# A change to a kernel

A Trainium2 kernel in raw Bass. Each change is traced through the code before it is run; then its result is given, and at the end why.

## The inputs

The reference program's inputs, by name, type and shape:

~~~text
x: float32 [4, 64, 64, 256]
L0_conv_kernel: float32 [3, 3, 256, 256]
L0_conv_bias: float32 [256]
L0_conv_offset_kernel: float32 [3, 3, 256, 27]
L0_conv_offset_bias: float32 [27]
L0_ffn_router_w: float32 [8, 256]
L0_ffn_w1: float32 [8, 256, 256]
L0_ffn_b1: float32 [8, 256]
L0_ffn_w2: float32 [8, 256, 256]
L0_ffn_b2: float32 [8, 256]
~~~

## The kernel

This version passes the check below.

~~~python
import concourse.bass as bass
from concourse import mybir
from contextlib import ExitStack
BATCH, H, W, C = 4, 64, 64, 256
P = 128
KC = C // P
TAPS, CORNERS = 9, 4
NOFF = 3 * TAPS
NE = 8
TILES = H * W // P
BT = 4
BLOCKS = TILES // BT
SUPERS = BATCH * BLOCKS
PAD = H + 1
XR = 4
PAIRS = 2 * TAPS
UNITS = 2 * PAIRS
RING = 12
GROUPS = UNITS // RING
GP = RING // 2
BILS = 3
LAG = 2
ACCS = NE * BT
SETUP = 9
ROUTE = 1 + 2 * BT + 2 + 5
MATH = 18
SUM_SLOT, NORM_SLOT, TURN_SLOT, LOGIT_SLOT, TOP_SLOT, MIX_SLOT = 2, 3, 4, 5, 5, 6
POW_SLOT, START_SLOT = 8, 11
ACT_LAG = 1
L1_SLOT = [5 + 2 * e for e in range(NE)]
L2_SLOT = [6 + 2 * e for e in range(NE)]
ACC_SLOT = [7 + 2 * e for e in range(NE)]
def lin(i, a, c):
    return i * a + c
def metaformer_kernel(nc, x, wc, bias_rows, low_row, woff, offbias, rwt, w1, b1, w2, ident_c, grid_c, sel_c, iota_c, out):
    fp32, f32r = mybir.dt.float32, mybir.dt.float32r
    i32, u32 = mybir.dt.int32, mybir.dt.uint32
    ALU, ACT = mybir.AluOpType, mybir.ActivationFunctionType
    table = nc.dram_tensor("corner_table", [BATCH * PAD * PAD, CORNERS * C], fp32, kind="Internal").ap()
    table_v = table.rearrange("(b y x) (q c) -> b y x q c", y=PAD, x=PAD, q=CORNERS)
    x_blocks = x.rearrange("b (n r) w c -> (b n) (r w) c", r=2 * BT).rearrange("n (t p) c -> n p t c", p=P)
    out_blocks = out.rearrange("b (n r) w c -> (b n) (r w) c", r=2 * BT).rearrange("n (t p) c -> n p t c", p=P)
    ctx = ExitStack()
    with ctx:
        def sb(name, shape, dt=fp32):
            return ctx.enter_context(nc.sbuf_tensor(name, shape, dt))
        def sem(name):
            return ctx.enter_context(nc.semaphore(name))
        wc_hi, wc_lo = sb("wc_hi", [P, TAPS * KC * C], f32r), sb("wc_lo", [P, TAPS * KC * C], f32r)
        w1_hi, w1_lo = sb("w1_hi", [P, NE * KC * C], f32r), sb("w1_lo", [P, NE * KC * C], f32r)
        w2_sb = sb("w2_sb", [P, NE * KC * C])
        rw_hi, rw_lo = sb("rw_hi", [P, KC, NE], f32r), sb("rw_lo", [P, KC, NE], f32r)
        biases, ones_r = sb("biases", [P, 3, C], f32r), sb("ones_r", [P, P], f32r)
        b1_sb, low = sb("b1_sb", [P, NE, KC]), sb("low", [P, 1])
        ident, iota8 = sb("ident", [P, P]), sb("iota8", [P, NE])
        sel, offb = sb("sel", [P, NOFF + 1]), sb("offb", [P, NOFF])
        wall = sb("wall", [P, CORNERS, (SUPERS + 1) * UNITS])
        rows = sb("rows", [P, (SUPERS + 1) * UNITS], i32)
        bt_hi, bt_lo = sb("bt_hi", [P, 2, 4 * P], f32r), sb("bt_lo", [P, 2, 4 * P], f32r)
        ut_hi, ut_lo = sb("ut_hi", [P, KC, BT * P], f32r), sb("ut_lo", [P, KC, BT * P], f32r)
        stats, mv = sb("stats", [P, BT, 6]), sb("mv", [P, BT, 2])
        veps, rstd, mhalf = sb("veps", [P, BT]), sb("rstd", [P, BT]), sb("mhalf", [P, BT])
        imgrow = sb("imgrow", [P, 1])
        rows_st, w_st = sb("rows_st", [P, UNITS], i32), sb("w_st", [P, CORNERS, UNITS])
        logit, top8, topi = sb("logit", [P, BT, NE]), sb("top8", [P, BT, 8]), sb("topi", [P, BT, 8], u32)
        topf, gap, tnh = sb("topf", [P, BT, 2]), sb("gap", [P, BT]), sb("tnh", [P, BT])
        tw, hot, comb = sb("tw", [P, BT, 2]), sb("hot", [P, BT, 2, NE]), sb("comb", [P, BT, NE])
        grid = sb("grid", [P, TILES, 18])
        PART, XB, OFFS, TMP, MSK = (3 * H * W, XR * BT * C, TILES * NOFF, TILES * 18, TILES * 9)
        b_words = RING * CORNERS * C + BILS * 2 * C + 3 * BT * C + 2 * KC * BT * P
        a_words = PART + XB + OFFS + 3 * TMP + MSK
        arena = sb("arena", [P, max(a_words, b_words)])
        at_word = [0]
        def carve(n):
            at_word[0] += n
            return arena[:, at_word[0] - n:at_word[0]]
        part = carve(PART).rearrange("p (g r) -> p g r", g=3)
        xb = [carve(BT * C).rearrange("p (t c) -> p t c", c=C) for _ in range(XR)]
        off = carve(OFFS).rearrange("p (t o) -> p t o", o=NOFF)
        g = carve(TMP).rearrange("p (t o) -> p t o", o=18)
        t1 = carve(TMP).rearrange("p (t o) -> p t o", o=18)
        gf = carve(TMP).rearrange("p (t o) -> p t o", o=18)
        msk = carve(MSK).rearrange("p (t o) -> p t o", o=9)
        woff_words = KC * 3 * P
        stage_woff = arena[:, PART + XB + OFFS:PART + XB + OFFS + woff_words]
        stage_rw = arena[:, PART + XB + OFFS + woff_words:PART + XB + OFFS + woff_words + KC * NE]
        stage_bias = xb[2].rearrange("p t c -> p (t c)")[:, 0:3 * C]
        stage_bias_hi = biases[:, :, :].rearrange("p n c -> p (n c)")
        at_word[0] = 0
        ring = [carve(CORNERS * C) for _ in range(RING)]
        bil = [carve(2 * C).rearrange("p (t c) -> p t c", c=C) for _ in range(BILS)]
        tok = carve(BT * C).rearrange("p (t c) -> p t c", c=C)
        nrm = carve(BT * C).rearrange("p (t c) -> p t c", c=C)
        acc = carve(BT * C).rearrange("p (t c) -> p t c", c=C)
        hid = [carve(KC * BT * P).rearrange("p (k n) -> p k n", k=KC) for _ in range(2)]
        psum = ctx.enter_context(nc.psum_tensor("psum", [P, 8, 512], fp32))
        woff_hi = bt_hi[:, :, :].rearrange("p a b -> p (a b)")[:, 0:woff_words].rearrange("p (k g m) -> p k g m", k=KC, g=3)
        woff_lo = bt_lo[:, :, :].rearrange("p a b -> p (a b)")[:, 0:woff_words].rearrange("p (k g m) -> p k g m", k=KC, g=3)
        wc_stage = wall[:, :, :].rearrange("p q n -> p (q n)")[:, 0:TAPS * KC * C]
        s_const, s_wc, s_w1, s_w2 = sem("s_const"), sem("s_wc"), sem("s_w1"), sem("s_w2")
        s_zero, s_border, s_setup, s_split = sem("s_zero"), sem("s_border"), sem("s_setup"), sem("s_split")
        s_part0, s_fence, s_half = sem("s_part0"), sem("s_fence"), sem("s_half")
        a_x = [sem(f"a_x{r}") for r in range(XR)]
        a_tab = [sem(f"a_tab{r}") for r in range(XR)]
        a_bst, a_agg, a_eps, a_rstd, a_xn = (sem(n) for n in ("a_bst", "a_agg", "a_eps", "a_rstd", "a_xn"))
        a_tr, a_hi, a_lo, a_part = (sem(n) for n in ("a_tr", "a_hi", "a_lo", "a_part"))
        a_evs, a_evv, a_off, a_offev, a_sig, a_math = (sem(n) for n in ("a_evs", "a_evv", "a_off", "a_offev", "a_sig", "a_math"))
        g_ready = [sem(f"g_ready{r}") for r in range(RING)]
        staged, first_corner, stt, tr, hi_done, lo_done, conv_done = (
            sem(n) for n in ("staged", "first_corner", "stt", "tr", "hi_done", "lo_done", "conv_done"))
        xres, t_done, bst, agg, eps_done, rstd_done, u_done, acc0 = (
            sem(n) for n in ("xres", "t_done", "bst", "agg", "eps_done", "rstd_done", "u_done", "acc0"))
        tu, uthi, utlo, lg, route, tanh_done = (sem(n) for n in ("tu", "uthi", "utlo", "lg", "route", "tanh_done"))
        l1, gelu, l2, acc_done, out_done = (sem(n) for n in ("l1", "gelu", "l2", "acc_done", "out_done"))
        def at(eng, s, value):
            if isinstance(value, int) and value <= 0:
                return
            eng.wait_ge(s, value)
        def at_alone(eng, s, value):
            if isinstance(value, int):
                return at(eng, s, value)
            eng.wait_ge(s, value)
            eng.sem_inc(s_fence, 1)
        def one(a, i):
            if isinstance(i, int):
                return a[i]
            rest = " ".join("abcd"[:len(a.shape) - 2])
            return a[bass.ds(i, 1)].rearrange(f"o p {rest} -> (o p) {rest}")
        def step_items(b, j, lag):
            if isinstance(b, int):
                n = BLOCKS * b + j - lag
                return None if n < 0 or n >= SUPERS else (n // BLOCKS, n % BLOCKS)
            return (b, j - lag) if j >= lag else (b - 1, j - lag + BLOCKS)
        def stage_a(eng, body):
            for j in range(BLOCKS):
                body(0, j)
            with eng.Fori(1, BATCH) as b:
                for j in range(BLOCKS):
                    body(b, j)
            for j in range(4):
                body(BATCH, j)
        def stage_bc(eng, body):
            body(0)
            body(1)
            with eng.Fori(2, SUPERS) as s:
                body(s)
            body(SUPERS)
            body(SUPERS + 1)
        def has_conv(s):
            return not isinstance(s, int) or s < SUPERS
        def has_moe(s):
            return not isinstance(s, int) or 1 <= s <= SUPERS
        def experts(s, p, slots):
            return ([(e, s - 1) for e in range(NE) if slots[e] == p and has_moe(s)]
                    + [(e, s - 2) for e in range(NE) if slots[e] == p + PAIRS and not (isinstance(s, int) and s < 2)])
        def has_pair(s, p):
            return has_conv(s) if p >= 0 else has_conv(s - 1) and has_moe(s)
        def off_tiles(j):
            return (max(0, BT * j - 1), BT * j + 3 if j < BLOCKS - 1 else TILES)
        def evacuate(eng, n, gi, dx, done):
            bb, jj = n
            dy, sx = gi - 1, dx - 1
            row = 2 * BT * jj - dy
            first, last = max(row, 0), min(row + 2 * BT, H)
            lo_c, hi_c = max(0, sx), W + min(0, sx)
            src = psum[32 * dx:32 * dx + 32, 2 + gi, :].rearrange("p (r w) -> p r w", w=W)[:, first - row:last - row, lo_c:hi_c]
            dst = part[32 * dx:32 * dx + 32, gi, :].rearrange("p (r w) -> p r w", w=W)[:, first:last, lo_c - sx:hi_c - sx]
            if isinstance(bb, int) and bb == 0 and jj == 0:
                eng.wait_ge(s_part0, 1)
            if jj == 0:
                at(eng, a_off, lin(bb, BLOCKS, 0))
            at(eng, a_part, lin(bb, 3 * BLOCKS, 3 * jj + gi + 1))
            if eng is nc.scalar:
                eng.activation(dst, src, ACT.Copy).then_inc(done, 1)
            else:
                eng.tensor_copy(dst, src).then_inc(done, 1)
        block = ctx.enter_context(nc.Block())
        @block.sync
        def _(sp):
            for dst, src in ((ident[:], ident_c), (grid[:], grid_c), (sel[:], sel_c), (iota8[:], iota_c),
                             (stage_woff, woff), (offb[:], offbias.partition_broadcast(P)),
                             (stage_rw, rwt), (stage_bias, bias_rows), (low[:], low_row), (b1_sb[:], b1)):
                sp.dma_start(dst, src).then_inc(s_const, 16)
            def body(b, j):
                if (n := step_items(b, j, 0)) is not None:
                    bb, jj = n
                    r = jj % XR
                    at_alone(sp, a_tab[r], lin(bb, 128 * BLOCKS // XR, 128 * (jj // XR)))
                    if isinstance(b, int) and b == 0 and j == 2:
                        sp.wait_ge(s_setup, SETUP)
                    if isinstance(b, int) and b == 0 and j == XR - 1:
                        sp.wait_ge(s_border, 16 * 6 * BATCH)
                    at_alone(sp, a_tr, lin(bb, BLOCKS, jj - XR + 1))
                    sp.dma_start(xb[r], one(x_blocks, lin(bb, BLOCKS, jj))).then_inc(a_x[r], 16)
                    if isinstance(b, int) and b == 0 and j == 1:
                        sp.dma_start(w2_sb[:], w1).then_inc(s_w1, 16)
                        sp.dma_start(wc_stage, wc).then_inc(s_wc, 16)
                if (n := step_items(b, j, 2)) is not None:
                    bb, jj = n
                    r = jj % XR
                    at_alone(sp, a_xn, lin(bb, BT * BLOCKS, BT * (jj + 1)))
                    for q in range(CORNERS):
                        for half in range(2):
                            y0 = 2 * BT * jj + half + 1 - q // 2
                            x0 = 1 - q % 2
                            dst = one(table_v, bb)[y0:y0 + 2 * BT - 1:2, x0:x0 + W, q, :].rearrange("t x c -> x t c")
                            sp.dma_start(dst, xb[r][half * W:(half + 1) * W, :, :]).then_inc(a_tab[r], 16)
            stage_a(sp, body)
            sp.wait_ge(s_split, 16)
            sp.dma_start(w2_sb[:], w2).then_inc(s_w2, 16)
            def body(s):
                if not (isinstance(s, int) and s < 2):
                    at_alone(sp, acc_done, lin(s, ACCS, -ACCS))
                    sp.dma_start(one(out_blocks, s - 2), acc).then_inc(out_done, 16)
                if has_conv(s):
                    if isinstance(s, int) and s == 0:
                        sp.wait_ge(a_math, BATCH * MATH)
                        for r in range(XR):
                            sp.wait_ge(a_tab[r], 128 * SUPERS // XR)
                        sp.dma_start(tok, x_blocks[0]).then_inc(xres, 16)
                    else:
                        at_alone(sp, acc0, s)
                        sp.dma_start(tok, one(x_blocks, s)).then_inc(xres, 16)
            stage_bc(sp, body)
            sp.wait_ge(out_done, 16 * SUPERS)
        @block.gpsimd
        def _(pool):
            pool.memset(mhalf[:], -0.5).then_inc(s_half, 1)
            pool.memset(part[:, :, :], 0.0).then_inc(s_part0, 1)
            def split(hi, lo, src, n, k, parts):
                c = n // parts
                sl = slice(k * c, (k + 1) * c)
                pool.tensor_copy(hi[:, sl], src[:, sl]).then_inc(s_split, 1)
                pool.wait_ge(s_split, 2 * pieces[0] + 1)
                pool.tensor_tensor(out=lo[:, sl], in0=src[:, sl], in1=hi[:, sl].bitcast(fp32), op=ALU.subtract).then_inc(s_split, 1)
                pieces[0] += 1
            pieces = [0]
            def body(b, j):
                if (n := step_items(b, j, 0)) is not None:
                    bb, jj = n
                    at(pool, a_eps, lin(bb, BLOCKS, jj + 1))
                    pool.tensor_tensor(out=rstd[:], in0=veps[:], in1=mhalf[:], op=ALU.pow).then_inc(a_rstd, 1)
                if isinstance(b, int) and b == 0:
                    if j < 4:
                        pool.wait_ge(s_w1, 16)
                        split(w1_hi, w1_lo, w2_sb, NE * KC * C, j, 4)
                    else:
                        pool.wait_ge(s_wc, 16)
                        split(wc_hi, wc_lo, wc_stage, TAPS * KC * C, j - 4, 4)
            pool.wait_ge(s_half, 1)
            stage_a(pool, body)
            pool.wait_ge(s_border, 16 * 6 * BATCH)
            for r in range(XR):
                pool.wait_ge(a_tab[r], 128 * SUPERS // XR)
            def body(s):
                for p in range(PAIRS):
                    if has_conv(s):
                        at_alone(pool, stt, lin(s, 6 * PAIRS, 6 * (p - GP) + 6))
                        if p % GP == 0:
                            at_alone(pool, staged, lin(s, 2 * GROUPS, 2 * (p // GP) + 2))
                        for u in (2 * p, 2 * p + 1):
                            pool.indirect_dma_start(
                                ring[u % RING], None, table,
                                bass.IndirectOffsetOnAxis(ap=rows_st[:, u:u + 1], axis=0)).then_inc(g_ready[u % RING], 16)
                    if has_moe(s):
                        if p == POW_SLOT:
                            at(pool, eps_done, s)
                            pool.tensor_tensor(out=rstd[:], in0=veps[:], in1=mhalf[:], op=ALU.pow).then_inc(rstd_done, 1)
                        if p == START_SLOT:
                            at_alone(pool, u_done, lin(s, BT, 0))
                            at(pool, out_done, lin(s, 16, -16))
                            pool.tensor_tensor(out=acc, in0=tok, in1=nrm, op=ALU.add).then_inc(acc0, 1)
            stage_bc(pool, body)
        @block.scalar
        def _(act):
            act.wait_ge(s_zero, 1)
            z = xb[XR - 1].rearrange("p t c -> p (t c)")
            for b in range(BATCH):
                act.dma_start(table_v[b, 0, :, 0:2, :].rearrange("x q c -> x (q c)"), z[0:PAD, 0:2 * C]).then_inc(s_border, 16)
                act.dma_start(table_v[b, PAD - 1, :, 2:4, :].rearrange("x q c -> x (q c)"), z[0:PAD, 0:2 * C]).then_inc(s_border, 16)
                for x0, q, y0 in ((0, 0, 1), (0, 2, 0), (PAD - 1, 1, 1), (PAD - 1, 3, 0)):
                    act.dma_start(table_v[b, y0:y0 + H, x0, q, :], z[0:H, 0:C]).then_inc(s_border, 16)
            def body(b, j):
                if (n := step_items(b, j, 1)) is not None:
                    bb, jj = n
                    for k in range(KC):
                        at(act, a_tr, lin(bb, BLOCKS, jj + 1))
                        at(act, a_part, lin(bb, 3 * BLOCKS, 3 * jj))
                        act.activation(ut_hi[:, k, :], psum[:, k, :], ACT.Copy).then_inc(a_hi, 1)
                if (n := step_items(b, j, 2)) is not None:
                    for gi, dx in ((0, 0), (0, 1), (1, 0), (1, 1), (2, 0)):
                        evacuate(act, n, gi, dx, a_evs)
                if j == 3 and not (isinstance(b, int) and b == 0):
                    at(act, a_offev, lin(b, BLOCKS, 0))
                    act.activation(msk, off[:, :, 18:27], ACT.Sigmoid).then_inc(a_sig, 1)
            stage_a(act, body)
            def body(s):
                for p in range(PAIRS):
                    if has_conv(s):
                        for t in range(2):
                            u = 2 * p + t
                            if u % RING == 0:
                                at(act, staged, lin(s, 2 * GROUPS, 2 * (u // RING) + 2))
                            if t == 0:
                                at(act, tr, lin(s, PAIRS, p - BILS + 1))
                            at(act, g_ready[u % RING], lin(s, 16 * GROUPS, 16 * (u // RING) + 16))
                            act.activation(bil[p % BILS][:, t, :], ring[u % RING][:, 0:C], ACT.Copy,
                                           scale=w_st[:, 0, u:u + 1]).then_inc(first_corner, 1)
                    q = p - LAG - ACT_LAG
                    if has_pair(s, q):
                        at(act, tr, lin(s, PAIRS, q + 1))
                        at(act, conv_done, lin(s, PAIRS, q - 1))
                        act.activation(bt_hi[:, q % 2, :], psum[:, 2 + q % 2, :], ACT.Copy).then_inc(hi_done, 1)
                    if has_moe(s):
                        if p == TURN_SLOT + ACT_LAG:
                            for k in range(KC):
                                at(act, tu, s * 1)
                                act.activation(ut_hi[:, k, :], psum[:, 4 + k, :], ACT.Copy).then_inc(uthi, 1)
                        if p == TOP_SLOT + ACT_LAG:
                            at(act, route, lin(s, ROUTE, 2 * BT + 3 - ROUTE))
                            act.activation(tnh[:], gap[:], ACT.Tanh, scale=0.5).then_inc(tanh_done, 1)
                    for e, m in experts(s, p, [slot + ACT_LAG for slot in L1_SLOT]):
                        for mm in range(KC):
                            at(act, l1, lin(m, 2 * NE, 2 * e + mm + 1))
                            at(act, l2, lin(m, 2 * NE, 2 * (e - 1)))
                            act.activation(hid[e % 2][:, mm, :], psum[:, 4 + mm, :], ACT.Gelu,
                                           bias=b1_sb[:, e, mm:mm + 1]).then_inc(gelu, 1)
            stage_bc(act, body)
        @block.vector
        def _(dve):
            dve.memset(xb[XR - 1], 0.0).then_inc(s_zero, 1)
            dve.memset(imgrow[:], 0.0).then_inc(s_setup, 1)
            dve.memset(rows[:, SUPERS * UNITS:], 0).then_inc(s_setup, 1)
            dve.wait_ge(s_const, 160)
            whf = woff_hi.rearrange("p k g m -> p (k g m)")
            wlf = woff_lo.rearrange("p k g m -> p (k g m)")
            dve.tensor_copy(whf, stage_woff).then_inc(s_setup, 1)
            rhf, rlf = (w[:].rearrange("p k e -> p (k e)") for w in (rw_hi, rw_lo))
            bf = biases[:].rearrange("p n c -> p (n c)")
            dve.tensor_copy(rhf, stage_rw).then_inc(s_setup, 1)
            dve.tensor_copy(bf, stage_bias).then_inc(s_setup, 1)
            dve.tensor_scalar(ones_r[:], ident[:], 0.0, 1.0, ALU.mult, ALU.add).then_inc(s_setup, 1)
            dve.wait_ge(s_setup, 6)
            dve.tensor_tensor(wlf, stage_woff, whf.bitcast(fp32), ALU.subtract).then_inc(s_setup, 1)
            dve.tensor_tensor(rlf, stage_rw, rhf.bitcast(fp32), ALU.subtract).then_inc(s_setup, 1)
            dve.scalar_tensor_tensor(out=bf, in0=bf.bitcast(fp32), scalar=low[:, 0:1], in1=stage_bias,
                                     op0=ALU.mult, op1=ALU.add).then_inc(s_setup, 1)
            dve.wait_ge(s_setup, SETUP)
            def norm_stats(src, ready, base, names):
                i, off_n = base
                s_b, s_a, s_e = names
                for t in range(BT):
                    if ready is not None:
                        at(dve, *ready)
                    dve.bn_stats(out=stats[:, t, :], in_=src[:, t, :]).then_inc(s_b, 1)
                for t in range(BT):
                    at_alone(dve, s_b, lin(i, BT * off_n[0], BT * off_n[1] + t + 1))
                    dve.bn_aggr(out=mv[:, t, :], in_=stats[:, t, :]).then_inc(s_a, 1)
                at(dve, s_a, lin(i, BT * off_n[0], BT * off_n[1] + BT))
            def image_math(bi):
                k = [0]
                def link(ins):
                    k[0] += 1
                    ins.then_inc(a_math, 1)
                    dve.wait_ge(a_math, lin(bi, MATH, k[0]))
                at(dve, a_offev, lin(bi, BLOCKS, BLOCKS))
                link(dve.tensor_tensor(g, off[:, :, 0:18], grid[:], ALU.add))
                link(dve.tensor_scalar(g, g, 0.0, float(PAD), ALU.max, ALU.min))
                link(dve.tensor_copy(t1.bitcast(i32), g))
                link(dve.tensor_copy(gf, t1.bitcast(i32)))
                link(dve.tensor_tensor(t1, gf, g, ALU.is_gt))
                link(dve.tensor_tensor(gf, gf, t1, ALU.subtract))
                link(dve.tensor_scalar(gf, gf, float(PAD - 1), None, ALU.min))
                link(dve.tensor_tensor(g, g, gf, ALU.subtract))
                link(dve.tensor_scalar(t1, g, -1.0, 1.0, ALU.mult, ALU.add))
                dve.wait_ge(a_sig, lin(bi, 1, 1))
                link(dve.tensor_tensor(g[:, :, 0:9], g[:, :, 0:9], msk, ALU.mult))
                link(dve.tensor_tensor(t1[:, :, 0:9], t1[:, :, 0:9], msk, ALU.mult))
                if isinstance(bi, int):
                    dve.wait_ge(s_split, 16)
                def by_unit(a):
                    return a.rearrange("p (h k t) -> p h k t", k=TAPS, t=2)
                def taps(a):
                    return a.rearrange("p (h t) k -> p h k t", t=2)
                cols = slice(bi * TILES * TAPS, (bi + 1) * TILES * TAPS) if isinstance(bi, int) else bass.ds(bi * (TILES * TAPS), TILES * TAPS)
                ys, xs = (t1[:, :, 0:9], g[:, :, 0:9]), (t1[:, :, 9:18], g[:, :, 9:18])
                for q in range(CORNERS):
                    link(dve.tensor_tensor(by_unit(wall[:, q, cols]), taps(ys[q // 2]), taps(xs[q % 2]), ALU.mult))
                link(dve.scalar_tensor_tensor(out=gf[:, :, 0:9], in0=gf[:, :, 0:9], scalar=float(PAD),
                                              in1=gf[:, :, 9:18], op0=ALU.mult, op1=ALU.add))
                link(dve.tensor_scalar(by_unit(rows[:, cols]), taps(gf[:, :, 0:9]), imgrow[:, 0:1], None, ALU.add))
                link(dve.tensor_scalar(imgrow[:], imgrow[:], float(PAD * PAD), None, ALU.add))
                assert k[0] == MATH
            def body(b, j):
                if (n := step_items(b, j, 0)) is not None:
                    bb, jj = n
                    r = jj % XR
                    norm_stats(xb[r], (a_x[r], lin(bb, 16 * BLOCKS // XR, 16 * (jj // XR) + 16)),
                               (bb, (BLOCKS, jj)), (a_bst, a_agg, a_eps))
                    dve.tensor_scalar(veps[:], mv[:, :, 1], 1e-6, None, ALU.add).then_inc(a_eps, 1)
                if (n := step_items(b, j, 1)) is not None:
                    bb, jj = n
                    for k in range(KC):
                        at(dve, a_hi, lin(bb, KC * BLOCKS, KC * jj + k + 1))
                        dve.tensor_tensor(ut_lo[:, k, :], psum[:, k, :], ut_hi[:, k, :].bitcast(fp32), ALU.subtract).then_inc(a_lo, 1)
                if (n := step_items(b, j, 2)) is not None:
                    for gi, dx in ((0, 2), (1, 2), (2, 1), (2, 2)):
                        evacuate(dve, n, gi, dx, a_evv)
                if (n := step_items(b, j, 4)) is not None:
                    bb, jj = n
                    t0, tn = off_tiles(jj)
                    at(dve, a_off, lin(bb, BLOCKS, jj + 1))
                    src = psum[:, 5 + jj % 2, 0:(tn - t0) * (NOFF + 1)].rearrange("p (t o) -> p t o", o=NOFF + 1)[:, :, 0:NOFF]
                    dve.tensor_tensor(off[:, t0:tn, :], src, offb[:, :].unsqueeze(1).to_broadcast([P, tn - t0, NOFF]), ALU.add).then_inc(a_offev, 1)
                if j == 3 and not (isinstance(b, int) and b == 0):
                    image_math(b - 1)
                if (n := step_items(b, j, 0)) is not None:
                    bb, jj = n
                    r = jj % XR
                    for t in range(BT):
                        at(dve, a_rstd, lin(bb, BLOCKS, jj + 1))
                        dve.tensor_scalar(xb[r][:, t, :], xb[r][:, t, :], mv[:, t, 0:1], rstd[:, t:t + 1],
                                          ALU.subtract, ALU.mult).then_inc(a_xn, 1)
            stage_a(dve, body)
            dve.memset(wall[:, :, SUPERS * UNITS:], 0.0).then_inc(a_math, 1)
            dve.wait_ge(a_math, BATCH * MATH + 1)
            def stage_group(s, gr):
                n0 = lin(s, UNITS, gr * RING)
                cols = slice(n0, n0 + RING) if isinstance(s, int) else bass.ds(n0, RING)
                u = slice(gr * RING, (gr + 1) * RING)
                dve.tensor_copy(rows_st[:, u], rows[:, cols]).then_inc(staged, 1)
                dve.tensor_copy(w_st[:, :, u], wall[:, :, cols]).then_inc(staged, 1)
            def moe_step(s, p):
                m = s - 1
                if p == SUM_SLOT:
                    norm_stats(tok, (t_done, lin(s, 2, 0)), (m, (1, 0)), (bst, agg, eps_done))
                    dve.tensor_scalar(veps[:], mv[:, :, 1], 1e-5, None, ALU.add).then_inc(eps_done, 1)
                if p == NORM_SLOT:
                    for t in range(BT):
                        at(dve, rstd_done, s * 1)
                        dve.tensor_scalar(nrm[:, t, :], tok[:, t, :], mv[:, t, 0:1], rstd[:, t:t + 1],
                                          ALU.subtract, ALU.mult).then_inc(u_done, 1)
                if p == TURN_SLOT:
                    for k in range(KC):
                        at(dve, uthi, lin(m, KC, k + 1))
                        dve.tensor_tensor(ut_lo[:, k, :], psum[:, 4 + k, :], ut_hi[:, k, :].bitcast(fp32), ALU.subtract).then_inc(utlo, 1)
                if p == TOP_SLOT:
                    at(dve, lg, s * 1)
                    dve.tensor_copy(logit[:].rearrange("p t e -> p (t e)"), psum[:, 6, 0:BT * NE]).then_inc(route, 1)
                    at_alone(dve, route, lin(m, ROUTE, 1))
                    for t in range(BT):
                        dve.max(out=top8[:, t, :], in_=logit[:, t, :]).then_inc(route, 1)
                    at_alone(dve, route, lin(m, ROUTE, BT + 1))
                    for t in range(BT):
                        dve.max_index(out=topi[:, t, :], in_max=top8[:, t, :], in_values=logit[:, t, :]).then_inc(route, 1)
                    dve.tensor_tensor(gap[:], top8[:, :, 0], top8[:, :, 1], ALU.subtract).then_inc(route, 1)
                    at(dve, route, lin(m, ROUTE, 2 * BT + 1))
                    dve.tensor_copy(topf[:], topi[:, :, 0:2]).then_inc(route, 1)
                if p == MIX_SLOT:
                    at(dve, tanh_done, s * 1)
                    dve.tensor_scalar(tw[:, :, 0], tnh[:], 0.5, 0.5, ALU.mult, ALU.add).then_inc(route, 1)
                    dve.tensor_scalar(tw[:, :, 1], tnh[:], -0.5, 0.5, ALU.mult, ALU.add).then_inc(route, 1)
                    at(dve, route, lin(m, ROUTE, 2 * BT + 3))
                    dve.tensor_tensor(hot[:], iota8[:].unsqueeze(1).unsqueeze(1).to_broadcast([P, BT, 2, NE]),
                                      topf[:].unsqueeze(3).to_broadcast([P, BT, 2, NE]), ALU.is_equal).then_inc(route, 1)
                    at(dve, route, lin(m, ROUTE, 2 * BT + 6))
                    dve.tensor_tensor(hot[:], hot[:], tw[:].unsqueeze(3).to_broadcast([P, BT, 2, NE]), ALU.mult).then_inc(route, 1)
                    at(dve, route, lin(m, ROUTE, 2 * BT + 7))
                    dve.tensor_tensor(comb[:], hot[:, :, 0, :], hot[:, :, 1, :], ALU.add).then_inc(route, 1)
            def add_experts(s, p):
                for e, m in experts(s, p, ACC_SLOT):
                    if e == 0:
                        at(dve, acc0, lin(m, 1, 1))
                        at(dve, route, lin(m, ROUTE, ROUTE))
                    else:
                        at(dve, acc_done, lin(m, ACCS, BT * e))
                    for t in range(BT):
                        if t % 2 == 0:
                            at(dve, l2, lin(m, 2 * NE, 2 * e + t // 2 + 1))
                        dve.scalar_tensor_tensor(out=acc[:, t, :], in0=psum[:, 6 + t // 2, (t % 2) * C:(t % 2 + 1) * C],
                                                 scalar=comb[:, t, e:e + 1], in1=acc[:, t, :],
                                                 op0=ALU.mult, op1=ALU.add).then_inc(acc_done, 1)
            def body(s):
                for p in range(PAIRS):
                    if has_moe(s) and p == SUM_SLOT:
                        for h in range(2):
                            at(dve, conv_done, lin(s, PAIRS, 0))
                            at(dve, xres, s * 16)
                            dve.tensor_tensor(tok[:, 2 * h:2 * h + 2, :], psum[:, h, :].rearrange("p (t c) -> p t c", c=C),
                                              tok[:, 2 * h:2 * h + 2, :], ALU.add).then_inc(t_done, 1)
                    if has_conv(s):
                        at(dve, first_corner, lin(s, 2 * PAIRS, 2 * p + 2))
                        for q in range(1, CORNERS):
                            for t in range(2):
                                u = 2 * p + t
                                if q > 1:
                                    at(dve, stt, lin(s, 6 * PAIRS, 6 * p + 2 * (q - 2) + t + 1))
                                dst = bil[p % BILS][:, t, :]
                                dve.scalar_tensor_tensor(out=dst, in0=ring[u % RING][:, q * C:(q + 1) * C],
                                                         scalar=w_st[:, q, u:u + 1], in1=dst,
                                                         op0=ALU.mult, op1=ALU.add).then_inc(stt, 1)
                    if has_pair(s, p - LAG):
                        pp = (p - LAG) % 2
                        at(dve, hi_done, lin(s, PAIRS, p - LAG + 1))
                        dve.tensor_tensor(bt_lo[:, pp, :], psum[:, 2 + pp, :], bt_hi[:, pp, :].bitcast(fp32),
                                          ALU.subtract).then_inc(lo_done, 1)
                    if has_conv(s):
                        if p == 0:
                            stage_group(s, GROUPS - 1)
                        elif p % GP == 0:
                            stage_group(s + 1, p // GP - 1)
                    if has_moe(s):
                        moe_step(s, p)
                    add_experts(s, p)
            stage_group(0, 0)
            stage_group(0, 1)
            stage_bc(dve, body)
        @block.tensor
        def _(pe):
            def product(dst, lhs, rhs, first, last):
                for n, (a, c) in enumerate(((0, 0), (0, 1), (1, 0))):
                    ins = pe.matmul(dst, lhs[a], rhs[c], start=first and n == 0, stop=last and n == 2, skip_group_check=True)
                return ins
            pe.wait_ge(s_setup, SETUP)
            def body(b, j):
                if (n := step_items(b, j, 3)) is not None:
                    bb, jj = n
                    t0, tn = off_tiles(jj)
                    at(pe, a_evs, lin(bb, 5 * BLOCKS, 5 * (jj + 1)))
                    at(pe, a_evv, lin(bb, 4 * BLOCKS, 4 * (jj + 1)))
                    at(pe, a_offev, lin(bb, BLOCKS, jj - 1))
                    for t in range(t0, tn):
                        dst = psum[:, 5 + jj % 2, (t - t0) * (NOFF + 1):(t - t0 + 1) * (NOFF + 1)]
                        for gi in range(3):
                            ins = pe.matmul(dst, part[:, gi, t * P:(t + 1) * P], sel[:], start=gi == 0, stop=gi == 2)
                    ins.then_inc(a_off, 1)
                if (n := step_items(b, j, 0)) is not None:
                    bb, jj = n
                    r = jj % XR
                    at(pe, a_xn, lin(bb, BT * BLOCKS, BT * (jj + 1)))
                    at(pe, a_lo, lin(bb, KC * BLOCKS, KC * jj))
                    for k in range(KC):
                        for t in range(BT):
                            ins = pe.transpose(psum[:, k, t * P:(t + 1) * P], xb[r][:, t, k * P:(k + 1) * P], ident[:])
                    ins.then_inc(a_tr, 1)
                if (n := step_items(b, j, 1)) is not None:
                    bb, jj = n
                    at(pe, a_lo, lin(bb, KC * BLOCKS, KC * (jj + 1)))
                    at(pe, a_evs, lin(bb, 5 * BLOCKS, 5 * jj))
                    at(pe, a_evv, lin(bb, 4 * BLOCKS, 4 * jj))
                    for gi in range(3):
                        for k in range(KC):
                            ins = product(psum[:, 2 + gi, :], (woff_hi[:, k, gi, :], woff_lo[:, k, gi, :]),
                                          (ut_hi[:, k, :], ut_lo[:, k, :]), k == 0, k == KC - 1)
                        ins.then_inc(a_part, 1)
            stage_a(pe, body)
            pe.wait_ge(s_split, 16)
            pe.wait_ge(s_w2, 16)
            pe.wait_ge(a_math, BATCH * MATH + 1)
            def weight(pair_, tap, k, m=None):
                n = (tap * KC + k) * C
                sl = slice(n, n + C) if m is None else slice(n + m * P, n + (m + 1) * P)
                return tuple(w[:, sl] for w in pair_)
            def bias(dst, j, n):
                pe.matmul(dst.rearrange("p (t c) -> p t c", c=C), ones_r[32 * j:32 * j + 2, :],
                          biases[32 * j:32 * j + 2, n:n + 1, :].to_broadcast([2, 2, C]), start=True, stop=False, skip_group_check=True)
            def conv(s, p):
                h = p // TAPS
                at(pe, lo_done, lin(s, PAIRS, p + 1))
                if p % TAPS == 0:
                    at(pe, t_done, lin(s, 2, 0))
                    bias(psum[:, h, :], 0, 2)
                for t in range(2):
                    for k in range(KC):
                        n = k * 2 * P + t * P
                        ins = product(psum[:, h, t * C:(t + 1) * C], (bt_hi[:, p % 2, n:n + P], bt_lo[:, p % 2, n:n + P]),
                                      weight((wc_hi, wc_lo), p % TAPS, k), False, p % TAPS == TAPS - 1 and k == KC - 1 and t == 1)
                ins.then_inc(conv_done, 1)
            def moe_step(s, p):
                m = s - 1
                if p == TURN_SLOT:
                    at(pe, u_done, lin(s, BT, 0))
                    at(pe, gelu, lin(m, 2 * NE, 0))
                    for k in range(KC):
                        for t in range(BT):
                            ins = pe.transpose(psum[:, 4 + k, t * P:(t + 1) * P], nrm[:, t, k * P:(k + 1) * P], ident[:])
                    ins.then_inc(tu, 1)
                if p == LOGIT_SLOT:
                    at(pe, utlo, lin(s, KC, 0))
                    at(pe, acc_done, lin(m, ACCS, 0))
                    for t in range(BT):
                        for k in range(KC):
                            ts = slice(t * P, (t + 1) * P)
                            ins = product(psum[:, 6, t * NE:(t + 1) * NE], (ut_hi[:, k, ts], ut_lo[:, k, ts]),
                                          (rw_hi[:, k, :], rw_lo[:, k, :]), k == 0, k == KC - 1)
                    ins.then_inc(lg, 1)
            def expert_step(s, p):
                for e, m in experts(s, p, L2_SLOT):
                    for h in range(2):
                        if h == 0:
                            at(pe, gelu, lin(m, 2 * NE, 2 * e + 2))
                        if e > 0:
                            at(pe, acc_done, lin(m, ACCS, BT * (e - 1) + 2 * (h + 1)))
                        elif h == 0:
                            at(pe, route, lin(m, ROUTE, 1))
                        bias(psum[:, 6 + h, :], e % 4, e // 4)
                        for t in (2 * h, 2 * h + 1):
                            for k in range(KC):
                                ins = pe.matmul(psum[:, 6 + h, (t % 2) * C:(t % 2 + 1) * C], hid[e % 2][:, k, t * P:(t + 1) * P],
                                                weight((w2_sb,), e, k)[0], start=False, stop=k == KC - 1, skip_group_check=True)
                        ins.then_inc(l2, 1)
                for e, m in experts(s, p, L1_SLOT):
                    for mm in range(KC):
                        at(pe, gelu, lin(m, 2 * NE, 2 * (e - 1) + mm + 1 if e else 0))
                        for k in range(KC):
                            ins = product(psum[:, 4 + mm, :], weight((w1_hi, w1_lo), e, k, mm),
                                          (ut_hi[:, k, :], ut_lo[:, k, :]), k == 0, k == KC - 1)
                        ins.then_inc(l1, 1)
            def body(s):
                for p in range(PAIRS):
                    if has_moe(s):
                        moe_step(s, p)
                    expert_step(s, p)
                    if has_pair(s, p - LAG):
                        conv(s, p - LAG) if p >= LAG else conv(s - 1, p - LAG + PAIRS)
                    if has_conv(s):
                        at(pe, stt, lin(s, 6 * PAIRS, 6 * p + 6))
                        at(pe, lo_done, lin(s, PAIRS, p - 1))
                        for k in range(KC):
                            for t in range(2):
                                n = k * 2 * P + t * P
                                ins = pe.transpose(psum[:, 2 + p % 2, n:n + P], bil[p % BILS][:, t, k * P:(k + 1) * P], ident[:])
                        ins.then_inc(tr, 1)
            stage_bc(pe, body)
def kernel(x, L0_conv_kernel, L0_conv_bias, L0_conv_offset_kernel, L0_conv_offset_bias, L0_ffn_router_w,
           L0_ffn_w1, L0_ffn_b1, L0_ffn_w2, L0_ffn_b2):
    import numpy as np
    import concourse.bacc as bacc
    from concourse import mybir as mb
    from concourse.bass_utils import run_bass_kernel_spmd
    def by_partition(w):
        w = np.asarray(w).reshape(-1, KC, P, w.shape[-1])
        return np.ascontiguousarray(w.transpose(2, 0, 1, 3)).reshape(P, -1)
    order = [2 * k for k in range(TAPS)] + [2 * k + 1 for k in range(TAPS)] + list(range(2 * TAPS, NOFF))
    woff = np.zeros((P, KC, 3, P), np.float32)
    ok = np.asarray(L0_conv_offset_kernel).reshape(3, 3, KC, P, NOFF)[..., order]
    for dx in range(3):
        woff[:, :, :, 32 * dx:32 * dx + NOFF] = ok[:, dx].transpose(2, 1, 0, 3)
    sel = np.zeros((P, NOFF + 1), np.float32)
    for dx in range(3):
        sel[32 * dx + np.arange(NOFF), np.arange(NOFF)] = 1.0
    bias_rows, low = np.zeros((P, 3, C), np.float32), np.zeros((P, 1), np.float32)
    low[1::32] = -1.0
    for r in range(2):
        bias_rows[r::32, 0] = np.asarray(L0_ffn_b2)[:4]
        bias_rows[r::32, 1] = np.asarray(L0_ffn_b2)[4:]
        bias_rows[r, 2] = np.asarray(L0_conv_bias)
    pix = np.arange(TILES)[None, :] * P + np.arange(P)[:, None]
    ys = (pix // W)[:, :, None] + 1 + (np.arange(TAPS) // 3 - 1)
    xs = (pix % W)[:, :, None] + 1 + (np.arange(TAPS) % 3 - 1)
    grid = np.concatenate([ys, xs], -1).astype(np.float32)
    arrays = {
        "x": np.asarray(x),
        "wc": by_partition(L0_conv_kernel),
        "bias_rows": bias_rows.reshape(P, -1),
        "low": low,
        "woff": woff.reshape(P, -1),
        "offbias": np.asarray(L0_conv_offset_bias)[order],
        "rwt": by_partition(np.asarray(L0_ffn_router_w).T),
        "w1": by_partition(L0_ffn_w1),
        "b1": np.asarray(L0_ffn_b1).reshape(NE, KC, P).transpose(2, 0, 1),
        "w2": by_partition(L0_ffn_w2),
        "ident": np.eye(P, dtype=np.float32),
        "grid": grid,
        "sel": sel,
        "iota": np.tile(np.arange(NE, dtype=np.float32), (P, 1)),
    }
    nc = bacc.Bacc("TRN2", target_bir_lowering=False, num_devices=1)
    sent, args = {}, []
    for name, a in arrays.items():
        sent[f"in_{name}"] = np.ascontiguousarray(a)
        args.append(nc.dram_tensor(f"in_{name}", a.shape, mb.dt.float32, kind="ExternalInput").ap())
    out = nc.dram_tensor("out", (BATCH, H, W, C), mb.dt.float32, kind="ExternalOutput").ap()
    metaformer_kernel(nc, *args, out)
    return run_bass_kernel_spmd(nc, [sent], core_ids=[0]).results[0]["out"]
~~~

## The check

Each version is built for the chip and then run in the instruction-level simulator with its race detector on. The run must end, and the outputs must be finite and agree with the reference within bounds. A version can fail by a data race, a semaphore race, a deadlock, NaN or inf, wrong values, a read of memory that it has not written, or a refusal by the build. The simulator fills memory that was never written with NaN and refuses most reads of bytes that still belong to an earlier tile.

## Change 1, to the kernel above

~~~diff
--- before.py
+++ after.py
@@ -20,6 +20,8 @@
 GP = RING // 2
 BILS = 3
 LAG = 2
+ACT_PARTS = ((0, 0), (0, 1), (0, 2), (1, 0), (1, 1), (2, 0), (2, 1))
+DVE_PARTS = ((1, 2), (2, 2))
 ACCS = NE * BT
 SETUP = 9
 ROUTE = 1 + 2 * BT + 2 + 5
@@ -288,7 +290,7 @@
                         at(act, a_part, lin(bb, 3 * BLOCKS, 3 * jj))
                         act.activation(ut_hi[:, k, :], psum[:, k, :], ACT.Copy).then_inc(a_hi, 1)
                 if (n := step_items(b, j, 2)) is not None:
-                    for gi, dx in ((0, 0), (0, 1), (1, 0), (1, 1), (2, 0)):
+                    for gi, dx in ACT_PARTS:
                         evacuate(act, n, gi, dx, a_evs)
                 if j == 3 and not (isinstance(b, int) and b == 0):
                     at(act, a_offev, lin(b, BLOCKS, 0))
@@ -403,8 +405,15 @@
                     for k in range(KC):
                         at(dve, a_hi, lin(bb, KC * BLOCKS, KC * jj + k + 1))
                         dve.tensor_tensor(ut_lo[:, k, :], psum[:, k, :], ut_hi[:, k, :].bitcast(fp32), ALU.subtract).then_inc(a_lo, 1)
+                if (n := step_items(b, j, 0)) is not None:
+                    bb, jj = n
+                    r = jj % XR
+                    for t in range(BT):
+                        at(dve, a_rstd, lin(bb, BLOCKS, jj + 1))
+                        dve.tensor_scalar(xb[r][:, t, :], xb[r][:, t, :], mv[:, t, 0:1], rstd[:, t:t + 1],
+                                          ALU.subtract, ALU.mult).then_inc(a_xn, 1)
                 if (n := step_items(b, j, 2)) is not None:
-                    for gi, dx in ((0, 2), (1, 2), (2, 1), (2, 2)):
+                    for gi, dx in DVE_PARTS:
                         evacuate(dve, n, gi, dx, a_evv)
                 if (n := step_items(b, j, 4)) is not None:
                     bb, jj = n
@@ -414,13 +423,6 @@
                     dve.tensor_tensor(off[:, t0:tn, :], src, offb[:, :].unsqueeze(1).to_broadcast([P, tn - t0, NOFF]), ALU.add).then_inc(a_offev, 1)
                 if j == 3 and not (isinstance(b, int) and b == 0):
                     image_math(b - 1)
-                if (n := step_items(b, j, 0)) is not None:
-                    bb, jj = n
-                    r = jj % XR
-                    for t in range(BT):
-                        at(dve, a_rstd, lin(bb, BLOCKS, jj + 1))
-                        dve.tensor_scalar(xb[r][:, t, :], xb[r][:, t, :], mv[:, t, 0:1], rstd[:, t:t + 1],
-                                          ALU.subtract, ALU.mult).then_inc(a_xn, 1)
             stage_a(dve, body)
             dve.memset(wall[:, :, SUPERS * UNITS:], 0.0).then_inc(a_math, 1)
             dve.wait_ge(a_math, BATCH * MATH + 1)
@@ -523,17 +525,6 @@
                 return ins
             pe.wait_ge(s_setup, SETUP)
             def body(b, j):
-                if (n := step_items(b, j, 3)) is not None:
-                    bb, jj = n
-                    t0, tn = off_tiles(jj)
-                    at(pe, a_evs, lin(bb, 5 * BLOCKS, 5 * (jj + 1)))
-                    at(pe, a_evv, lin(bb, 4 * BLOCKS, 4 * (jj + 1)))
-                    at(pe, a_offev, lin(bb, BLOCKS, jj - 1))
-                    for t in range(t0, tn):
-                        dst = psum[:, 5 + jj % 2, (t - t0) * (NOFF + 1):(t - t0 + 1) * (NOFF + 1)]
-                        for gi in range(3):
-                            ins = pe.matmul(dst, part[:, gi, t * P:(t + 1) * P], sel[:], start=gi == 0, stop=gi == 2)
-                    ins.then_inc(a_off, 1)
                 if (n := step_items(b, j, 0)) is not None:
                     bb, jj = n
                     r = jj % XR
@@ -543,11 +534,22 @@
                         for t in range(BT):
                             ins = pe.transpose(psum[:, k, t * P:(t + 1) * P], xb[r][:, t, k * P:(k + 1) * P], ident[:])
                     ins.then_inc(a_tr, 1)
+                if (n := step_items(b, j, 3)) is not None:
+                    bb, jj = n
+                    t0, tn = off_tiles(jj)
+                    at(pe, a_evs, lin(bb, len(ACT_PARTS) * BLOCKS, len(ACT_PARTS) * (jj + 1)))
+                    at(pe, a_evv, lin(bb, len(DVE_PARTS) * BLOCKS, len(DVE_PARTS) * (jj + 1)))
+                    at(pe, a_offev, lin(bb, BLOCKS, jj - 1))
+                    for t in range(t0, tn):
+                        dst = psum[:, 5 + jj % 2, (t - t0) * (NOFF + 1):(t - t0 + 1) * (NOFF + 1)]
+                        for gi in range(3):
+                            ins = pe.matmul(dst, part[:, gi, t * P:(t + 1) * P], sel[:], start=gi == 0, stop=gi == 2)
+                    ins.then_inc(a_off, 1)
                 if (n := step_items(b, j, 1)) is not None:
                     bb, jj = n
                     at(pe, a_lo, lin(bb, KC * BLOCKS, KC * (jj + 1)))
-                    at(pe, a_evs, lin(bb, 5 * BLOCKS, 5 * jj))
-                    at(pe, a_evv, lin(bb, 4 * BLOCKS, 4 * jj))
+                    at(pe, a_evs, lin(bb, len(ACT_PARTS) * BLOCKS, len(ACT_PARTS) * jj))
+                    at(pe, a_evv, lin(bb, len(DVE_PARTS) * BLOCKS, len(DVE_PARTS) * jj))
                     for gi in range(3):
                         for k in range(KC):
                             ins = product(psum[:, 2 + gi, :], (woff_hi[:, k, gi, :], woff_lo[:, k, gi, :]),
~~~

### Trace

1. Diff inventory.
 - Constants: `ACT_PARTS` has seven (gi, dx) pairs and `DVE_PARTS` two.
 - Scalar: `evacuate` loops over `ACT_PARTS`, reading PSUM banks 2..4, writing `part`, incrementing `a_evs`.
 - Vector: the `xb` normalisation (`a_xn`) moves from the end of the body to just after `ut_lo`; `evacuate` loops over `DVE_PARTS` (`a_evv`).
 - Tensor: the offset matmuls (banks 5 and 6, `a_off`) move behind the transposes (banks 0 and 1, `a_tr`); the `a_evs`/`a_evv` waits use the lengths.

2. Coverage of `part`. Scalar takes 00, 01, 02, 10, 11, 20, 21 and Vector takes 12, 22. That is all nine pairs, each once. The newly assigned scalar pairs are 02 and 21. Pair 02 has `sx=1`, so it reads psum[64:96, 2, rows, 1:64] and writes columns 0:63. Pair 21 has `sx=0` and `row=8*jj-1`; for jj=0 `first=0`, and the source slice is 1:8. Both are fp32 PSUM reads written to SBUF by an activation copy, starting at partitions 64 and 32, which is legal. The column at a shifted edge stays at the `s_part0` zero, which each engine awaits in its first item.

3. Counts. Seven increments per item on `a_evs` give 56 per image and 224 in all; two on `a_evv` give 16 and 64. The off wait for item m is 7(m+1) and 2(m+1): m=0 gives 7 and 2, m=12 (image 1, jj=4) gives 56+35=91 and 16+10=26, m=31 gives 224 and 64. The part-product wait for item m is 7m and 2m. No other line waits on these two semaphores, so no old 5 or 4 survives. One engine increments each, in order.

4. Do the two readers collide in a PSUM bank? In bank 3 Scalar reads partitions 0..63 and Vector 64..95. In bank 4 the split is the same. Bank 2 is scalar only. The Trainium skill's PSUM page says different 32-partition quadrants of one bank may be accessed together. Tensor rewrites banks 2..4 for item m only after 7m and 2m, meaning that all copies of item m-1 completed, and each copy waits for `a_part` at 3m+gi+1. While gi=2 is written in bank 4, the gi=1 reader is in bank 3. No overlap exists.

5. Does the Tensor reorder create a cycle? Let step n = 8b+j. Tensor now does transposes of n, off of n-3, products of n-1. Vector does statistics n, `ut_lo` n-1, normalise n, evacuate n-2, `off` n-4, math. Scalar does `ut_hi` n-1, evacuate n-2, sigmoid.
 - Sensitive trip n=10 (image 1, j=2): evacuation of item 8 has jj=0 and waits `a_off >= 8`, produced by off of item 7 in Tensor step 10.
 - That off now sits behind transposes of item 10, which need `a_xn >= 44` and `a_lo >= 20`.
 - `a_xn` 44 comes from Vector step 10 before its evacuation, thanks to the move. `a_lo` 20 comes from `ut_lo` of item 9, earlier in the same body. It needs `a_hi` 20, issued by Scalar at the top of step 10 before its evacuation.
 - Scalar's `a_hi` needs `a_tr >= 10` and `a_part >= 27`, both from Tensor step 9.
 The chain ends in earlier steps; no cycle at this point.

6. Remaining waits at step n. Off n-3 needs evacuations through n-3 (step n-1 on both engines) and `a_offev >= n-4`, from Vector step n-1. Products of n-1 need `a_evs` 7(n-1), the evacuation of n-2 in Scalar step n, whose possible `a_off` wait is met by the off just ahead on Tensor. Vector's `off` of n-4 needs Tensor step n-1. At n=0, 1 and 2 the missing items drop out and nonpositive waits are skipped. At n=34 off of item 31 runs with `a_evs` 224 from step 33; at n=35 Vector adds item 31 and the math follows. Every dependency runs backwards in steps or down the same step.

7. Normalisation moved earlier: who else touches its bytes? It reads `mv` (after the `a_agg` wait), `rstd` (after `a_rstd`) and `xb[r]` (after `a_x`). All those waits precede it still. The next step's `bn_aggr` writes `mv` only behind its `a_bst` wait, met by `bn_stats` issued after the normalisation, which covers that read; the next `veps` write follows on Vector, and Pool's next `pow` needs the later `a_eps`. Its new neighbours are `ut_lo`, writing another buffer, and `evacuate`, writing `part`: no shared bytes. Scalar's border DMAs read xb[3] before the load of j=3, guarded by `s_border` on SP, unchanged.

8. Did `image_math` rely on sitting before the normalisation? For register `bi` it has no `s_split` wait, while `wall` holds `wc_stage`. The order to the splits comes from `a_rstd` of image 1, whose `pow` follows the splits on Pool; image_math at step 11 used to follow the normalisation of step 10 and now also follows that of step 11. The protection is no weaker. `a_sig` comes from Scalar step 11, waiting for `a_offev >= 8`, which Vector issues before the math.

9. `part` while off reads it. Off of item m reads rows 8m-2..8m+5 (tiles 4m-1..4m+2); the evacuation of item m+1 writes from row 8m+7. These are disjoint, so delaying off behind transposes exposes nothing inside an image. At m=7 the read reaches row 63, below the next image's rows in time through the jj=0 `a_off` wait, which both engines keep in `evacuate`; later copies on each follow that one.

10. Could later off matmuls overrun banks? Item m writes bank 5+jj%2; the last reader of that bank is item m-2, covered by `a_offev >= m-1`. Transposes of n write banks 0 and 1 after `a_lo >= 2n`, which closes Vector's read, and Scalar's through `a_hi`. Accumulation groups in off remain closed one after another, with start at gi=0.

11. Stage B reuses `part` as `ring`. The gathers wait for `staged`, which follows the final math, all 32 `a_offev`, and hence all off reads. Image math is still behind that wait, so the handover holds.

12. Weighing. No fault is found. The riskiest new access is the cross-image evacuation of jj=0 against the delayed off of the previous image; `at(eng, a_off, lin(bb, BLOCKS, 0))` orders it, and the moved normalisation keeps it free of a cycle. The forecast is a pass.

Verdict before the run: it passes the check (chance of passing: 93 in 100).

### Result

The version passed the check.

## Why change 1 passed

A near version deadlocked:

~~~text
DeadlockException: Deadlock detected!
simulate(): machine quiescent with 6 timeline(s) still parked — deadlock:
  Core 0: PE waits for ACT, ACT waits for PE.
  The program has branches, so an instruction said to be still to come may never run.
  Core 0: PE is stuck at I-5194 (EventSemaphore, just before kernel.py:524): a_evs (Sem128) is 56 and must be >= 63. ACT I-1418 (Activation, kernel.py:176) adds 1 on each pass of its loop, and ACT is stuck in that loop at I-1477; 69 more instructions would add to it.
[cut]
~~~

From that version to this one:

~~~diff
--- before.py
+++ after.py
@@ -535,14 +535,4 @@
                             ins = pe.transpose(psum[:, k, t * P:(t + 1) * P], xb[r][:, t, k * P:(k + 1) * P], ident[:])
                     ins.then_inc(a_tr, 1)
-                if (n := step_items(b, j, 1)) is not None:
-                    bb, jj = n
-                    at(pe, a_lo, lin(bb, KC * BLOCKS, KC * (jj + 1)))
-                    at(pe, a_evs, lin(bb, len(ACT_PARTS) * BLOCKS, len(ACT_PARTS) * jj))
-                    at(pe, a_evv, lin(bb, len(DVE_PARTS) * BLOCKS, len(DVE_PARTS) * jj))
-                    for gi in range(3):
-                        for k in range(KC):
-                            ins = product(psum[:, 2 + gi, :], (woff_hi[:, k, gi, :], woff_lo[:, k, gi, :]),
-                                          (ut_hi[:, k, :], ut_lo[:, k, :]), k == 0, k == KC - 1)
-                        ins.then_inc(a_part, 1)
                 if (n := step_items(b, j, 3)) is not None:
                     bb, jj = n
@@ -556,4 +546,14 @@
                             ins = pe.matmul(dst, part[:, gi, t * P:(t + 1) * P], sel[:], start=gi == 0, stop=gi == 2)
                     ins.then_inc(a_off, 1)
+                if (n := step_items(b, j, 1)) is not None:
+                    bb, jj = n
+                    at(pe, a_lo, lin(bb, KC * BLOCKS, KC * (jj + 1)))
+                    at(pe, a_evs, lin(bb, len(ACT_PARTS) * BLOCKS, len(ACT_PARTS) * jj))
+                    at(pe, a_evv, lin(bb, len(DVE_PARTS) * BLOCKS, len(DVE_PARTS) * jj))
+                    for gi in range(3):
+                        for k in range(KC):
+                            ins = product(psum[:, 2 + gi, :], (woff_hi[:, k, gi, :], woff_lo[:, k, gi, :]),
+                                          (ut_hi[:, k, :], ut_lo[:, k, :]), k == 0, k == KC - 1)
+                        ins.then_inc(a_part, 1)
             stage_a(pe, body)
             pe.wait_ge(s_split, 16)
~~~

The fragile place is the image boundary on Tensor. At b=1, j=2 the engines handle item 8 (image 1, jj=0) in `evacuate`, which waits `at(eng, a_off, lin(bb, BLOCKS, 0))`, that is `a_off >= 8`. The eighth increment comes from the offset matmuls of item 7, in the same Tensor body. The products of item 9 in that body wait `a_evs >= lin(1, 56, 7) = 63`, which needs all seven scalar copies of item 8. So the offset matmuls must stand ahead of the products, and this version keeps them there.

The near version put the products first. Its message shows exactly that: `a_evs` is 56, eight items at seven each, and must be at least 63, with PE and ACT waiting on each other. The message does not name ACT's wait at I-1477; it is likely the `a_off` wait.

The change also places the transposes of item 10 ahead of the offset matmuls. They need `a_xn >= 44`. Vector issues those normalisations before its own `evacuate` only because the block was moved up. Left at the end, they would stand behind a wait for `a_off >= 8` and close a similar cycle (not run). The rule is from the code: each queue passes its waits in order, so a producer must not sit behind a wait that needs it.

On a chip. No chip run of this version is shown, and a pass in the simulator leaves that open.

The trace in hindsight. The forecast was right. Steps 5 and 6 decided it: step 5 follows `a_off >= 8` through `a_xn` 44, `a_lo` 20, `a_hi` 20 and `a_part` 27 back to earlier steps, and step 6 says the scalar wait is "met by the off just ahead on Tensor", the order whose reversal deadlocked. The near run's 56 and 63 agree with step 3's seven increments per item. The pass settles the doubt about a cycle at the image boundary in the simulator. No step rested on left-out lines.

To carry over. When blocks are reordered inside a software-pipelined body, trace the iteration that crosses an outer boundary with real semaphore values, and check on each queue that no wait stands ahead of the increment which, through the other engines, it needs.
